# A change to a kernel

A Trainium2 kernel in raw Bass. Each change is traced through the code before it is run; then its result is given, and at the end why.

## The inputs

The reference program's inputs, by name, type and shape:

~~~text
L0_attn_x: float32 [4, 1024, 128]
L0_attn_Wq: float32 [128, 128]
L0_attn_bq: float32 [128]
L0_attn_Wk: float32 [128, 128]
L0_attn_bk: float32 [128]
L0_attn_Wv: float32 [128, 128]
L0_attn_bv: float32 [128]
L0_ffn_Wqkv: float32 [6, 128, 3072]
L0_ffn_q_scale: float32 [6, 64]
L0_ffn_k_scale: float32 [6, 64]
L0_ffn_Wo: float32 [6, 1024, 128]
L0_ffn_ln_g: float32 [6, 128]
L0_ffn_ln_b: float32 [6, 128]
L0_ffn_W1: float32 [6, 128, 682]
L0_ffn_b1: float32 [6, 682]
L0_ffn_W2: float32 [6, 341, 128]
L0_ffn_b2: float32 [6, 128]
L0_c: float32 [4, 128]
L0_wmod: float32 [128, 768]
~~~

## The kernel

This version passes the check below. Parts that the changes do not touch are left out, as marked.

~~~python
from contextlib import ExitStack
import concourse.bass as bass
from concourse import mybir
F32 = mybir.dt.float32
BF16 = mybir.dt.bfloat16
F32R = mybir.dt.float32r
ALU = mybir.AluOpType
ACT = mybir.ActivationFunctionType
AX = mybir.AxisListType
P = 128
B, S, D = 4, 1024, 128
DEPTH, HEADS, DH, WIN = 6, 16, 64, 32
INNER = HEADS * DH
DFF = int(D * 4 * 2 / 3)
QK_SCALE = 8.0
TOK = B * S
TILES = TOK // P
TPB = S // P
OCT = 8
PAIRS = OCT // 2
UPT = HEADS // OCT
UNITS = TILES * UPT
UNROLL = 4 * UPT
TPI = UNROLL // UPT
STEPS = DEPTH * UNITS
KEYS = 2 * WIN
PITCH = S + 1
HIST = 1
CH = 3
CW = [P, P, DFF - 2 * P]
BLK = 512
BLOCKS = TOK // BLK
NEG = -1.0e30
LNEPS = 1e-5
PARTS = ((0, 0), (0, 1), (1, 0))
RN_SCALE = 256.0
FFN_BANKS = (4, 6, 7)
SECTIONS = ((0, 0), (1, 0), (0, 1), (1, 1), (2, 0), (2, 1))
SECTION_AT = {wo: k for k, wo in enumerate(SECTIONS)}
PIECES = len(SECTIONS) // 2
HALF = 2 * P
NORMS = ((0, 0), (1, 0), (0, 1), (2, 0), (1, 1), (3, 0), (2, 1), (3, 1))
NORM_AT = {bw: n for n, bw in enumerate(NORMS)}
def block_at(step, place):
    b = step // UNROLL - 2
    return b if step % UNROLL == place and 0 <= b < DEPTH * BLOCKS else None
def renewed_at(step, place):
    layer = (step - place) // UNITS
    return layer if (step - place) % UNITS == 0 and 0 < layer < DEPTH else None
def last_block_at(step, place):
    b = block_at(step, place)
    return b - (DEPTH - 1) * BLOCKS if b is not None and b >= (DEPTH - 1) * BLOCKS else None
def is_unit(n):
    return 0 <= n < STEPS
def build(nc, x, w_attn, b_qk, b_v, Wqkv, Wo, W1, W2, cols, b1_cols, gains, c_t, wmod, rot_tab, out):
    ctx = ExitStack()
    with ctx:
        def sb(name, shape, dt=F32):
            return ctx.enter_context(nc.sbuf_tensor(name, shape, dt))
        def shared(name, shape):
            with nc.sbuf_tensor(name, shape, F32) as t:
                return t
        def sem(name):
            return ctx.enter_context(nc.semaphore(name))
        psum = ctx.enter_context(nc.psum_tensor("psum", [P, 8, 512], F32))
        bank = [psum[:, i, :] for i in range(8)]
# ... lines 67 to 127 left out
        with ExitStack() as early:
            rot_raw = early.enter_context(nc.sbuf_tensor("rot_raw", [P, TPB, 2 * 2 * DH], F32))
            qk_gain = early.enter_context(nc.sbuf_tensor("qk_gain", [P, DEPTH, 2 * 2 * DH], F32))
            wraw = early.enter_context(nc.sbuf_tensor("wraw", [P, 2, 2, 512], F32))
            rstage = shared("rstage", [P, 2, TPB, 2 * 2 * DH])
            wstage = early.enter_context(nc.sbuf_tensor("wstage", [P, 2, 2, 2, 512], F32R))
# ... lines 134 to 141 left out
        wsplit = nc.dram_tensor("wsplit", (DEPTH - 1, len(SECTIONS), P, 2 * 512), F32, kind="Internal").ap()
        rsplit = nc.dram_tensor("rsplit", (DEPTH - 1, P, TPB * 2 * 2 * DH), F32, kind="Internal").ap()
# ... lines 144 to 168 left out
        def need(eng, what, value):
            if value > 0:
                eng.wait_ge(s[what], value)
        @block.sync
        def _(sp):
            for b in range(B):
                sp.dma_start(xtok[:, b * TPB:(b + 1) * TPB, :],
                             x[b].rearrange("(t p) d -> p t d", p=P)).then_inc(s["x_in" if b else "x_first"], 16)
            def raw_fetched(j):
                layer, k = j // PIECES, j % PIECES
# ... lines 179 to 197 left out
            def section_renewed(layer, k):
                if layer is None:
                    return
                w, oc = SECTIONS[k]
                if layer == 1 and k == 0:
                    for half in range(2):
                        sp.wait_ge(w_stored[half], 16 * ((DEPTH * PIECES - PIECES + half) // 2))
                sp.wait_ge(s[("projq_ready", "projk_ready", "vp_ready")[w]], layer * UNITS - 1 + oc)
                sp.dma_start(wparts[:, k, :, :].bitcast(F32).rearrange("p h n -> p (h n)"), wsplit[layer - 1, k]).then_inc(wparts_in[k], 16)
            def rotation_renewed(layer, half):
                if layer is None:
                    return
                if layer == 1 and half == 0:
                    sp.wait_ge(r_stored[1], 16 * 3)
                    sp.wait_ge(r_stored[0], 16 * 2)
                sp.wait_ge(s["rotk_ready"], layer * UNITS - (1 - half) * UNROLL)
                sp.dma_start(rot[:, half * TPI:(half + 1) * TPI, :, :, :].rearrange("p t k n d -> p (t k n d)"),
                             rsplit[layer - 1][:, half * TPI * 4 * DH:(half + 1) * TPI * 4 * DH]).then_inc(rot_in[half], 16)
            def output_renewed(layer):
                if layer is None:
                    return
                sp.wait_ge(s["wo_ready"], layer * TILES)
                sp.dma_start(wo[:, :, :].rearrange("p k n -> p (k n)"), Wo[layer]).then_inc(s["wo_in"], 16)
            def x_half(n):
# ... lines 222 to 231 left out
                need(sp, "f_out", n // UNROLL - BLOCKS + 1)
                tile = n // UPT % TILES
                col = tile * P + tile // TPB + HIST
                sp.dma_start(xsh[0:64, k % 2, :], xs_in[0:64, col:col + HALF]).then_inc(xsh_in[k % 2], 16)
                sp.dma_start(xsh[64:P, k % 2, :], xs_in[64:P, col - 1:col - 1 + HALF]).then_inc(xsh_in[k % 2], 16)
            def values_shifted(n):
                if not is_unit(n):
                    return
                tp, oc = n // UPT % 2, n % UPT
                need(sp, "vs_ready", n + 1)
                need(sp, "pv_ready", n - 3)
                sp.dma_start(vsh[WIN:P, tp, oc, :], vtok[0:P - WIN, tp, oc, :]).then_inc(vsh_in[n % 4], 16)
                sp.dma_start(vsh[0:WIN, tp, oc, :], vtok[P - WIN:P, 1 - tp, oc, :]).then_inc(vsh_in[n % 4], 16)
            def ffn_fetched(b):
                if b is None:
                    return
                if b == 0:
                    sp.wait_ge(s["pad_ready"], 1)
                need(sp, "x_mid_ready", b * TPI + TPI)
                need(sp, "f_t2", b)
                col = b % BLOCKS * BLK + b % BLOCKS // 2 + 1
                sp.dma_start(ff_x[0:64], x_mid[0:64, col:col + BLK]).then_inc(s["f_x"], 16)
                sp.dma_start(ff_x[64:P], x_mid[64:P, col - 1:col - 1 + BLK]).then_inc(s["f_x"], 16)
            out_v = out.rearrange("b (k t p) d -> (b k) p t d", t=4, p=P)
            def stored(k):
                if k is None:
                    return
                sp.wait_ge(s["yo_ready"], k + 1)
                sp.dma_start(out_v[k], yout[:, :, :]).then_inc(s["y_sent"], 16)
            for step in range(STEPS + 2 * UNROLL):
                x_half(step)
                section_renewed(renewed_at(step, 0), SECTION_AT[1, 1])
                ffn_fetched(block_at(step, 1))
                values_shifted(step - 4)
                stored(last_block_at(step, 7))
                rotation_renewed(renewed_at(step, -6), 0)
                section_renewed(renewed_at(step, -2), SECTION_AT[0, 0])
                section_renewed(renewed_at(step, -2), SECTION_AT[1, 0])
                section_renewed(renewed_at(step, -1), SECTION_AT[0, 1])
                section_renewed(renewed_at(step, 1), SECTION_AT[2, 0])
                section_renewed(renewed_at(step, 2), SECTION_AT[2, 1])
                rotation_renewed(renewed_at(step, 2), 1)
                output_renewed(renewed_at(step, 6))
            sp.wait_ge(s["y_sent"], 16 * BLOCKS)
        @block.gpsimd
        def _(pool):
            pool.memset(ident[:, :], 0.0).then_inc(s["id_zero"], 1)
            pool.wait_ge(s["id_zero"], 1)
            pool.affine_select(out=ident[:, :], in_=ident[:, :], compare_op=ALU.not_equal, fill=1.0, base=0,
                               pattern=[[-1, P]], channel_multiplier=1).then_inc(s["id_zero"], 1)
            pool.wait_ge(s["id_zero"], 2)
            pool.tensor_copy(ident_bf[:, :], ident[:, :]).then_inc(s["id_ready"], 1)
# ... lines 284 to 301 left out
            def global_inverse(n):
                pool.wait_ge(s["gmv_ready"], n + 1)
                pool.tensor_tensor(vare[:, :], mv[:, :, 1], eps_row[:, :], ALU.add).then_inc(s["gve_step"], 1)
                pool.wait_ge(s["gve_step"], n + 1)
                pool.tensor_tensor(rstd[:, :], vare[:, :], minus_half[:, :], ALU.pow).then_inc(s["grstd_ready"], 1)
# ... lines 307 to 330 left out
            pool.wait_ge(s["gxn_ready"], 2)
            for layer in range(4, DEPTH):
                rotary_gains(layer)
            done = 0
# ... lines 335 to 341 left out
            for half in range(2):
                pool.wait_ge(w_stored[half], 16 * ((DEPTH * PIECES - PIECES + half) // 2))
            pool.memset(kT[:, :, 0:WIN], 0.0)
            pool.memset(vtok[:, 1, :, :], 0.0).then_inc(s["overlays_set"], 1)
            def x_low(n):
                if not is_unit(n) or n % 4:
                    return
                h = n // 4 % 2
                part = (slice(None), slice(2 * h, 2 * h + 2), slice(None))
                pool.wait_ge(s["xhi_ready"], n // 4 + 1)
                pool.tensor_tensor(xlo[part], xsh[:, h, :].rearrange("p (a n) -> p a n", n=P), xhi[part].bitcast(F32),
                                   ALU.subtract).then_inc(s["xs_ready"], 1)
            x_low(0)
            global_inverse(2 * B - 1)
            pool.wait_ge(s["go_ready"], B * TPB)
            pool.memset(x_mid[:, 0:B * PITCH:PITCH], 0.0).then_inc(s["pad_ready"], 1)
            def rotated(n):
                if not is_unit(n):
                    return
                need(pool, "rotq_ready", n + 1)
                need(pool, "rotk_ready", n + 1)
                need(pool, "qkr_ready", n)
                pool.tensor_tensor(qks[:, :, :], rcos, rsin, ALU.add).then_inc(s["add_ready"], 1)
            def normed(n):
                if not is_unit(n):
                    return
                need(pool, "add_ready", n + 1)
                need(pool, "rn_ready", n + 1)
                need(pool, "trk_ready", n - 1)
                pool.tensor_tensor(qkr[:, n % 2, :, :], qks[:, :, :], rnorm[:, :].unsqueeze(2).to_broadcast([P, 2 * OCT, DH]),
                                   ALU.mult).then_inc(s["qkr_ready"], 1)
            def probabilities(n):
                if not is_unit(n):
                    return
                need(pool, "ri_ready", n + 1)
                need(pool, "pt_ready", n)
                pool.tensor_tensor(probn[:, :, :], prob[:, n % 2, :, :], psumr[:, n % 2, 1, :].unsqueeze(2).to_broadcast([P, OCT, KEYS]),
                                   ALU.mult).then_inc(s["pn_ready"], 1)
            for step in range(STEPS + 2 * UNROLL):
                if step:
                    x_low(step)
                probabilities(step - 5)
                rotated(step - 1)
                normed(step - 1)
        @block.scalar
        def _(act):
            act.preload_act_table_set("natural_log_exp_and_others")
            act.dma_start(c_col[:, :], c_t).then_inc(s["small_in"], 16)
            act.dma_start(wmod_sb[:, :], wmod).then_inc(s["small_in"], 16)
            act.dma_start(wa[:, :, :], w_attn).then_inc(s["small_in"], 16)
            act.dma_start(bqk_col[:, :], b_qk).then_inc(s["small_in"], 16)
            act.dma_start(bv_row[:, :], b_v.to_broadcast([P, D])).then_inc(s["small_in"], 16)
            act.dma_start(rot_raw[:, :, :].rearrange("p t n -> p (t n)"), rot_tab.rearrange("p t k n d -> p (t k n d)")).then_inc(s["gain_in"], 16)
            act.dma_start(qk_gain[:, :, :].rearrange("p l n -> p (l n)"),
                          gains.to_broadcast([P, DEPTH * 4 * DH])).then_inc(s["gain_in"], 16)
            act.dma_start(vec_cols[:, :, :], cols).then_inc(s["const_in"], 16)
            act.dma_start(b1_col[:, :, :, :], b1_cols).then_inc(s["const_in"], 16)
# ... lines 399 to 408 left out
            def normed_second(b, half):
                act.wait_ge(s["gtr_ready"], NORM_AT[b, 1] * 2 + half + 1)
                col = b * PITCH + HIST + half * 512
                act.activation(xs_in[:, col:col + 512], bank[5 if b == B - 1 and half else 7], ACT.Identity,
                               scale=mod_col[:, 4, b:b + 1], bias=mod_col[:, 3, b:b + 1]).then_inc(s["gout_ready"], 1)
            def projected(b, n):
# ... lines 415 to 435 left out
            for b in range(B):
# ... lines 437 to 439 left out
                for i in range(TPB):
# ... lines 441 to 448 left out
                    if i == 7 and b + 1 < B:
                        for n in range(4):
                            projected(b + 1, n)
            def attended(n):
                if not is_unit(n):
                    return
                tp, oc = n // UPT % 2, n % UPT
                need(act, "pv_ready", n + 1)
                need(act, "wo_ready", n // UPT - 1)
                act.activation(aoT[:, tp, oc * PAIRS:(oc + 1) * PAIRS, :].rearrange("p a (h n) -> p a h n", h=2),
                               psum[:, 6:8, 0:256].rearrange("p h (a n) -> p a h n", n=64), ACT.Copy).then_inc(s["aot_ready"], 1)
            def inverse_norm(n):
                if not is_unit(n):
                    return
                need(act, "sg_ready", n + 1)
                act.activation(lnss[:, :], ssg[:, :], ACT.Ln, scale=RN_SCALE * RN_SCALE).then_inc(s["ln_ready"], 1)
                need(act, "ln_ready", n + 1)
                need(act, "qkr_ready", n)
                act.activation(rnorm[:, :], lnss[:, :], ACT.Exp, scale=-0.5).then_inc(s["rn_ready"], 1)
            def x_high(n):
                if not is_unit(n) or n % 4:
                    return
                k = n // 4
                h = k % 2
                part = (slice(None), slice(2 * h, 2 * h + 2), slice(None))
                act.wait_ge(xsh_in[h], (k // 2 + 1) * 32)
                need(act, "vp_ready", n - 4)
                act.activation(xhi[part], xsh[:, h, :].rearrange("p (a n) -> p a n", n=P), ACT.Copy).then_inc(s["xhi_ready"], 1)
            def square(n, w):
                if not is_unit(n):
                    return
                need(act, ("projq_ready", "projk_ready")[w], n + 1)
                need(act, ("ssq_ready", "ssk_ready")[w], n)
                act.activation(sq[:, w * OCT:(w + 1) * OCT, :], bank[w].rearrange("p (h n) -> p h n", n=DH),
                               ACT.Square).then_inc(s[("sqq_ready", "sqk_ready")[w]], 1)
            def q_turned(n):
                if not is_unit(n):
                    return
                need(act, "trq_ready", n + 1)
                need(act, "sim_ready", n - 1)
                act.activation(qTs[:, n % 2, :, :], bank[2].rearrange("p (a n) -> p a n", a=PAIRS), ACT.Copy).then_inc(s["q_ready"], 1)
            def probabilities_turned(n):
                if not is_unit(n):
                    return
                need(act, "pt_ready", n + 1)
                need(act, "pv_ready", n)
                act.activation(probT[:, :, :], bank[4].rearrange("p (a n) -> p a n", a=PAIRS), ACT.Copy).then_inc(s["pts_ready"], 1)
            def values(n):
                if not is_unit(n):
                    return
                need(act, "vp_ready", n + 1)
                if n >= 2:
                    act.wait_ge(vsh_in[(n - 2) % 4], ((n - 2) // 4 + 1) * 32)
                act.activation(vtok[:, n // UPT % 2, n % UPT, :], bank[5], ACT.Copy).then_inc(s["vs_ready"], 1)
            def k_turned(n):
                if not is_unit(n):
                    return
                tp, oc = n // UPT % 2, n % UPT
                turned = bank[2].rearrange("p (a n) -> p a n", a=PAIRS)
                need(act, "trk_ready", n + 1)
                if tp == 1:
                    kept = keep[:, 0:1] if n // UPT % TPB == TPB - 1 else 1.0
                    act.activation(kT[:, oc * PAIRS:(oc + 1) * PAIRS, 0:WIN], turned[:, :, P - WIN:P], ACT.Identity, scale=kept)
                act.activation(kT[:, oc * PAIRS:(oc + 1) * PAIRS, WIN + tp * P:WIN + tp * P + P], turned, ACT.Copy).then_inc(s["qk_ready"], 1)
            def mask_seeded(n):
                if not is_unit(n):
                    return
                if n == 0:
                    act.wait_ge(s["bits_set"], 1)
                need(act, "sub_ready", n)
                entry = 1 if n // UPT % TPB else 0
                act.activation(bank[3].rearrange("p (a k) -> p a k", a=PAIRS),
                               mask[:, entry:entry + 1, :, :].rearrange("p a b k -> p a (b k)").to_broadcast([P, PAIRS, 2 * KEYS]),
                               ACT.Copy).then_inc(s["seed_ready"], 1)
            def exponential(n):
                if not is_unit(n):
                    return
                need(act, "sub_ready", n + 1)
                need(act, "pn_ready", n - 1)
                act.activation(prob[:, n % 2, :, :], sdiff[:, :, :], ACT.Exp).then_inc(s["p_ready"], 1)
            def ffn_inverse(b):
                if b is None:
                    return
                act.wait_ge(s["f_mv"], b + 1)
                act.activation(fvar[:, :], fmv[:, :, 1], ACT.Ln, bias=eps_row[:, 0:1]).then_inc(s["f_ln"], 1)
                act.wait_ge(s["f_ln"], b + 1)
                need(act, "f_no", b)
                act.activation(frstd[:, :], fvar[:, :], ACT.Exp, scale=-0.5).then_inc(s["f_rs"], 1)
            def ffn_affine(b):
                if b is None:
                    return
                layer = b // BLOCKS
                act.wait_ge(s["f_t2"], b + 1)
                need(act, "f_a", b * CH)
                act.activation(ff_n[:, :], bank[4], ACT.Identity, scale=lng_col[:, layer:layer + 1],
                               bias=lnb_col[:, layer:layer + 1]).then_inc(s["f_xnT"], 1)
            def ffn_gates(b):
                if b is None:
                    return
                act.preload_act_table(ACT.Gelu)
                for ch in range(CH):
                    w = CW[ch]
                    act.wait_ge(s["f_gate"], b * CH + ch + 1)
                    act.activation(gel[0:w, ch, :], bank[FFN_BANKS[ch]][0:w, :], ACT.Gelu,
                                   bias=b1_col[0:w, b // BLOCKS, 1, ch:ch + 1]).then_inc(s["f_gel"], 1)
                act.preload_act_table_set("natural_log_exp_and_others")
            def ffn_renewed(layer):
                if layer is None:
                    return
                act.wait_ge(s["f_y"], layer * BLOCKS)
                act.dma_start(w1[:, :], W1[layer]).then_inc(s["w1_in"], 16)
                act.dma_start(w2[:, :, :].rearrange("p k n -> p (k n)"), W2[layer]).then_inc(s["w2_in"], 16)
            act.wait_ge(s["const_in"], 16 * 2)
            act.preload_act_table_set("natural_log_exp_and_others")
            for step in range(STEPS + 2 * UNROLL):
                ffn_renewed(renewed_at(step, 15))
                mask_seeded(step - 3)
                ffn_inverse(block_at(step, 2))
                x_high(step)
                k_turned(step - 3)
                attended(step - 6)
                ffn_gates(block_at(step, 4))
                ffn_affine(block_at(step, 3))
                exponential(step - 4)
                square(step, 0)
                inverse_norm(step - 1)
                q_turned(step - 2)
                probabilities_turned(step - 5)
                square(step, 1)
                values(step - 3)
                if step == 2:
                    for half in range(2):
                        normed_second(B - 1, half)
        @block.tensor
        def _(pe):
            pe.wait_ge(s["silu_ready"], 1)
            pe.wait_ge(s["small_in"], 16 * 5)
            for k in range(6):
                mm = pe.matmul(bank[0][:, k * B:(k + 1) * B], wmod_sb[:, k * D:(k + 1) * D], silu_t[:, 2, :], start=True, stop=True)
# ... lines 588 to 594 left out
            def norm_turn(b, which, half):
                n = NORM_AT[b, which]
                out = bank[half]
                if which:
                    out = bank[5 if b == B - 1 and half else 7]
                    if half == 0:
                        pe.wait_ge(s["gvt_step"], 2 * min(b + 2, B))
                        pe.wait_ge(s["gout_ready"], 2 * b)
                    elif b < B - 1:
                        pe.wait_ge(s["gout_ready"], 2 * b + 1)
                pe.wait_ge(s["gxn_ready"], n + 1)
                src = xn_last if n == 2 * B - 1 else xn
                for i in range(4):
                    mm = pe.transpose(out[:, i * P:(i + 1) * P], src[:, half * 4 + i, :], ident[:, :])
                mm.then_inc(s["gtr_ready"], 1)
# ... lines 610 to 672 left out
            def project(out, n, w):
                ti, oc = n // UPT % TPI, n % UPT
                if n % UNITS < UPT and n >= UNITS:
                    pe.wait_ge(wparts_in[SECTION_AT[w, oc]], n // UNITS * 16)
                for k, (xp, wp_) in enumerate(PARTS):
                    mm = pe.matmul(out, xparts[xp][:, ti, :], wparts[:, SECTION_AT[w, oc], wp_, :], start=(k == 0), stop=(k == 2))
                return mm
            def projection(n, w):
                if not is_unit(n):
                    return
                if n == 0 and w == 0:
                    pe.wait_ge(s["overlays_set"], 1)
                if n % 4 == 0:
                    pe.wait_ge(s["xs_ready"], n // 4 + 1)
                need(pe, ("rotq_ready", "rotk_ready")[w], n)
                project(bank[w], n, w).then_inc(s[("projq_ready", "projk_ready")[w]], 1)
            def scores(n):
                if not is_unit(n):
                    return
                tp, oc = n // UPT % 2, n % UPT
                need(pe, "qk_ready", n + 1)
                need(pe, "seed_ready", n + 1)
                for a in range(PAIRS):
                    for half in range(2):
                        for w in (2 * half, 2 * half + 1):
                            for r in range(2):
                                c = (a * 2 + half) * KEYS
                                row = w % 2 * 64 + r * WIN
                                mm = pe.matmul(bank[3][row:row + WIN, c:c + KEYS],
                                               qTs[r * 64:r * 64 + 64, n % 2, a, w * WIN:w * WIN + WIN],
                                               kT[r * 64:r * 64 + 64, oc * PAIRS + a, tp * P + w * WIN:tp * P + w * WIN + KEYS],
                                               start=False, stop=(a == PAIRS - 1 and half == 1), skip_group_check=True)
                mm.then_inc(s["sim_ready"], 1)
            def turn_q(n):
                if not is_unit(n):
                    return
                need(pe, "qkr_ready", n + 1)
                need(pe, "qk_ready", n)
                for a in range(PAIRS):
                    mm = pe.transpose(bank[2][:, a * P:(a + 1) * P], qkr[:, n % 2, 2 * a:2 * a + 2, :].rearrange("p h n -> p (h n)"), ident[:, :])
                mm.then_inc(s["trq_ready"], 1)
            def turn_k(n):
                if not is_unit(n):
                    return
                need(pe, "q_ready", n + 1)
                for a in range(PAIRS):
                    mm = pe.transpose(bank[2][:, a * P:(a + 1) * P], qkr[:, n % 2, OCT + 2 * a:OCT + 2 * a + 2, :].rearrange("p h n -> p (h n)"),
                                      ident[:, :])
                mm.then_inc(s["trk_ready"], 1)
            def turn_probabilities(n, *ffn_in_4):
                if not is_unit(n):
                    return
                need(pe, "pn_ready", n + 1)
                need(pe, "pts_ready", n)
                for b, what, value in ffn_in_4:
                    if b is not None:
                        pe.wait_ge(s[what], value(b))
                for a in range(PAIRS):
                    mm = pe.transpose(bank[4][:, a * P:(a + 1) * P], probn[:, 2 * a:2 * a + 2, :].rearrange("p h n -> p (h n)"), ident[:, :])
                mm.then_inc(s["pt_ready"], 1)
            def value_projection(n):
                if not is_unit(n):
                    return
                need(pe, "vs_ready", n)
                if n == 0:
                    pe.wait_ge(s["gout_ready"], 2 * B)
                if n % 2:
                    need(pe, "x_mid_ready", (n - 4 + 1) // UPT)
                project(bank[5], n, 2).then_inc(s["vp_ready"], 1)
            def attend(n, ffn_in_67):
                if not is_unit(n):
                    return
                tp, oc = n // UPT % 2, n % UPT
                pe.wait_ge(vsh_in[n % 4], (n // 4 + 1) * 32)
                need(pe, "pts_ready", n + 1)
                need(pe, "aot_ready", n)
                if ffn_in_67 is not None:
                    pe.wait_ge(s["f_u"], ffn_in_67 * CH + CH)
                for a in range(PAIRS):
                    for w2 in range(2):
                        for r in range(2):
                            for wh in range(2):
                                mm = pe.matmul(bank[6 + wh][r * 64:r * 64 + 64, a * 64 + w2 * WIN:a * 64 + w2 * WIN + WIN],
                                               vwin[w2][wh * 64:wh * 64 + 64, tp, oc, (2 * a + r) * DH:(2 * a + r + 1) * DH],
                                               probT[wh * 64:wh * 64 + 64, a, w2 * 64 + r * WIN:w2 * 64 + r * WIN + WIN],
                                               start=True, stop=True)
                mm.then_inc(s["pv_ready"], 1)
            def output(n):
                if not is_unit(n) or n % UPT == 0:
                    return
                tp, tile = n // UPT % 2, n // UPT
                need(pe, "aot_ready", n + 1)
                need(pe, "vs_ready", min(n + 4, STEPS))
                need(pe, "x_mid_ready", tile)
                if tile % TILES == 0:
                    pe.wait_ge(s["wo_in"], tile // TILES * 16 + 16)
                for k in range(HEADS // 2):
                    mm = pe.matmul(bank[5][:, 0:P], wo[:, k, :], aoT[:, tp, k, :],
                                   start=(k == 0), stop=(k == HEADS // 2 - 1))
                mm.then_inc(s["wo_ready"], 1)
            def ffn_tokens(b):
                if b is None:
                    return
                pe.wait_ge(s["f_x"], b * 32 + 32)
                need(pe, "f_out", b)
                need(pe, "pts_ready", min(b * UNROLL + 2 * UNROLL + 1 - 4, STEPS))
                for i in range(TPI):
                    mm = pe.transpose(bank[4][:, i * P:(i + 1) * P], ff_x[:, i * P:(i + 1) * P], ident[:, :])
                mm.then_inc(s["f_t1"], 1)
            def turned_back(k, step):
                if k is None:
                    return
                pe.wait_ge(s["y_ready"], k + 1)
                need(pe, "pts_ready", min(step - 4, STEPS))
                for i in range(TPI):
                    mm = pe.transpose(bank[4][:, i * P:(i + 1) * P], yT[:, i * P:(i + 1) * P], ident[:, :])
                mm.then_inc(s["y_tr"], 1)
            def ffn_features(b):
                if b is None:
                    return
                pe.wait_ge(s["f_no"], b + 1)
                need(pe, "pts_ready", min(b * UNROLL + 2 * UNROLL + 2 - 4, STEPS))
                for i in range(TPI):
                    mm = pe.transpose(bank[4][:, i * P:(i + 1) * P], ff_x[:, i * P:(i + 1) * P], ident[:, :])
                mm.then_inc(s["f_t2"], 1)
            def ffn_up(b):
                if b is None:
                    return
                step = (b + 2) * UNROLL + 3
                layer = b // BLOCKS
                pe.wait_ge(s["w1_in"], layer * 16 + 16)
                pe.wait_ge(s["f_xnT"], b + 1)
                need(pe, "pts_ready", min(step - 4, STEPS))
                for ch in range(CH):
                    w = CW[ch]
                    if ch == 1:
                        need(pe, "f_u", b * CH)
                        need(pe, "aot_ready", min(step - 4, STEPS))
                    pe.matmul(bank[FFN_BANKS[ch]][0:w, :], w1[:, DFF + ch * P:DFF + ch * P + w], ff_n[:, :],
                              start=True, stop=True).then_inc(s["f_gate"], 1)
                for ch in range(CH):
                    w = CW[ch]
                    pe.wait_ge(s["f_gel"], b * CH + ch + 1)
                    pe.matmul(bank[FFN_BANKS[ch]][0:w, :], w1[:, ch * P:ch * P + w], ff_n[:, :],
                              start=True, stop=True).then_inc(s["f_a"], 1)
            def ffn_down(b):
                if b is None:
                    return
                pe.wait_ge(s["w2_in"], b // BLOCKS * 16 + 16)
                pe.wait_ge(s["f_u"], b * CH + CH)
                need(pe, "pts_ready", min((b + 2) * UNROLL + 4 - 4, STEPS))
                for ch in range(CH):
                    mm = pe.matmul(bank[4], w2[0:CW[ch], ch, :], gel[0:CW[ch], ch, :], start=(ch == 0), stop=(ch == CH - 1))
                mm.then_inc(s["f_y"], 1)
            pe.wait_ge(s["mask_ready"], 10)
            pe.matmul(bank[3].rearrange("p (a k) -> p a k", a=PAIRS), ident_bf[:, :],
                      mask[:, 0:1, :, :].rearrange("p a b k -> p a (b k)").to_broadcast([P, PAIRS, 2 * KEYS]),
                      start=True, stop=True, skip_group_check=True).then_inc(s["bits_set"], 1)
            for step in range(STEPS + 2 * UNROLL):
                projection(step, 0)
                scores(step - 3)
                turn_q(step - 2)
                turn_probabilities(step - 5, (block_at(step, 2), "f_no", lambda b: b + 1), (block_at(step, 3), "f_xnT", lambda b: b + 1),
                                   (block_at(step, 4), "f_u", lambda b: b * CH + 1), (block_at(step, 5), "f_out", lambda b: b + 1),
                                   (last_block_at(step, 7), "yo_ready", lambda k: k + 1))
                projection(step, 1)
                value_projection(step - 3)
                turn_k(step - 2)
                ffn_tokens(block_at(step, 1))
                turned_back(last_block_at(step, 6), step)
                attend(step - 5, block_at(step, 4))
                ffn_features(block_at(step, 2))
                ffn_down(block_at(step, 4))
                output(step - 6)
                ffn_up(block_at(step, 3))
                if step == 2:
                    for half in range(2):
                        norm_turn(B - 1, 1, half)
        @block.vector
        def _(dve):
            norms_done = [0]
            def global_stats(b, first, last):
                n = norms_done[0]
                if first == 0 and n:
                    dve.wait_ge(s["gxn_ready"], n)
                for i in range(first, last):
# ... lines 859 to 864 left out
            def global_normed(b):
                n = norms_done[0]
                dve.wait_ge(s["gmv_ready"], n + 1)
                dve.wait_ge(s["grstd_ready"], n + 1)
                dve.wait_ge(s["gtr_ready"], n * 2)
                dst = xn_last if n == 2 * B - 1 else xn
                for i in range(TPB):
                    ins = dve.tensor_scalar(dst[:, i, :], xtok[:, b * TPB + i, :], mv[:, i, 0:1], rstd[:, i:i + 1], ALU.subtract, ALU.mult)
                ins.then_inc(s["gxn_ready"], 1)
                norms_done[0] += 1
# ... lines 875 to 969 left out
            global_stats(B - 1, 0, TPB)
            def square_sum(n, w):
                if not is_unit(n):
                    return
                need(dve, ("sqq_ready", "sqk_ready")[w], n + 1)
                need(dve, "sg_ready", n)
                dve.tensor_reduce(ssq[:, w * OCT:(w + 1) * OCT, 0], sq[:, w * OCT:(w + 1) * OCT, :], AX.X,
                                  ALU.add).then_inc(s[("ssq_ready", "ssk_ready")[w]], 1)
            def guarded(n):
                if not is_unit(n):
                    return
                need(dve, "ssq_ready", n + 1)
                need(dve, "ssk_ready", n + 1)
                need(dve, "ln_ready", n)
                dve.tensor_reduce(ssg[:, :], ssq[:, :, :], AX.X, ALU.max).then_inc(s["sg_ready"], 1)
            def rotation(n, w):
                if not is_unit(n):
                    return
                H = DH // 2
                ti, layer = n // UPT % TPB, n // UNITS
                if w == 0 and n == 0:
                    dve.wait_ge(s["rot_made"], 1)
                if w == 0 and layer and n % UNITS in (0, UNROLL):
                    dve.wait_ge(rot_in[ti // TPI], layer * 16)
                need(dve, ("sqq_ready", "sqk_ready")[w], n + 1)
                need(dve, "add_ready", n)
                x3 = bank[w].rearrange("p (h d) -> p h d", d=DH)
                def table(k, lo, size):
                    return rot[:, ti, k, w, lo:lo + size].unsqueeze(1).to_broadcast([P, OCT, size])
                rc, rs = rcos[:, w * OCT:(w + 1) * OCT, :], rsin[:, w * OCT:(w + 1) * OCT, :]
                dve.tensor_tensor(rc, x3, table(0, 0, DH), ALU.mult)
                dve.tensor_tensor(rs[:, :, 0:H], x3[:, :, H:DH], table(1, 0, H), ALU.mult)
                dve.tensor_tensor(rs[:, :, H:DH], x3[:, :, 0:H], table(1, H, H), ALU.mult).then_inc(s[("rotq_ready", "rotk_ready")[w]], 1)
            def residual(n):
                if not is_unit(n) or n % UPT == 0:
                    return
                tile = n // UPT % TILES
                col = tile * P + tile // TPB
                need(dve, "wo_ready", n // UPT + 1)
                dve.tensor_tensor(x_mid[:, col + 1:col + 1 + P], bank[5][:, 0:P], xs_in[:, col + HIST:col + HIST + P],
                                  ALU.add).then_inc(s["x_mid_ready"], 1)
            def probability_sum(n):
                if not is_unit(n):
                    return
                need(dve, "p_ready", n + 1)
                need(dve, "pn_ready", n - 1)
                dve.tensor_reduce(psumr[:, n % 2, 0, :], prob[:, n % 2, :, :], AX.X, ALU.add).then_inc(s["sum_ready"], 1)
            def inverse_sum(n):
                if not is_unit(n):
                    return
                need(dve, "sum_ready", n + 1)
                dve.reciprocal(psumr[:, n % 2, 1, :], psumr[:, n % 2, 0, :]).then_inc(s["ri_ready"], 1)
            def row_maximum(n):
                if not is_unit(n):
                    return
                need(dve, "sim_ready", n + 1)
                dve.tensor_reduce(nmax[:, :], bank[3].rearrange("p (a k) -> p a k", k=KEYS), AX.X, ALU.max,
                                  negate=True).then_inc(s["max_ready"], 1)
            def below_maximum(n):
                if not is_unit(n):
                    return
                need(dve, "max_ready", n + 1)
                need(dve, "p_ready", n)
                dve.tensor_tensor(sdiff[:, :, :], bank[3].rearrange("p (a k) -> p a k", k=KEYS),
                                  nmax[:, :].unsqueeze(2).to_broadcast([P, OCT, KEYS]), ALU.add).then_inc(s["sub_ready"], 1)
            def ffn_statistics(b):
                if b is None:
                    return
                dve.wait_ge(s["f_t1"], b + 1)
                need(dve, "f_mv", b)
                for i in range(TPI):
                    dve.bn_stats(fst6[:, i, :], bank[4][:, i * P:(i + 1) * P]).then_inc(s["f_st"], 1)
                for i in range(TPI):
                    dve.wait_ge(s["f_st"], b * TPI + i + 1)
                    if i == 0:
                        need(dve, "f_no", b)
                    ins = dve.bn_aggr(fmv[:, i, :], fst6[:, i, :])
                ins.then_inc(s["f_mv"], 1)
            def ffn_normed(b):
                if b is None:
                    return
                dve.wait_ge(s["f_mv"], b + 1)
                dve.wait_ge(s["f_rs"], b + 1)
                for i in range(TPI):
                    ins = dve.tensor_scalar(ff_x[:, i * P:(i + 1) * P], bank[4][:, i * P:(i + 1) * P], fmv[:, i, 0:1],
                                            frstd[:, i:i + 1], ALU.subtract, ALU.mult)
                ins.then_inc(s["f_no"], 1)
            def ffn_gated(b):
                if b is None:
                    return
                for ch in range(CH):
                    w = CW[ch]
                    dve.wait_ge(s["f_a"], b * CH + ch + 1)
                    dve.scalar_tensor_tensor(out=gel[0:w, ch, :], in0=bank[FFN_BANKS[ch]][0:w, :],
                                             scalar=b1_col[0:w, b // BLOCKS, 0, ch:ch + 1], in1=gel[0:w, ch, :],
                                             op0=ALU.add, op1=ALU.mult).then_inc(s["f_u"], 1)
            def ffn_out(b):
                if b is None:
                    return
                layer, kb = b // BLOCKS, b % BLOCKS
                dve.wait_ge(s["f_y"], b + 1)
                col = kb * BLK + kb // 2 + 1
                dve.scalar_tensor_tensor(out=xs_in[:, col:col + BLK], in0=bank[4], scalar=b2_col[:, layer:layer + 1],
                                         in1=x_mid[:, col:col + BLK], op0=ALU.add, op1=ALU.add).then_inc(s["f_out"], 1)
            def scaled(k):
                if k is None:
                    return
                dve.wait_ge(s["f_out"], (DEPTH - 1) * BLOCKS + k + 1)
                need(dve, "y_tr", k)
                col = k * BLK + k // 2 + HIST
                dve.tensor_scalar(yT[:, :], xs_in[:, col:col + BLK], mod_col[:, 5, k // 2:k // 2 + 1], None, ALU.mult).then_inc(s["y_ready"], 1)
            def added(k):
                if k is None:
                    return
                dve.wait_ge(s["y_tr"], k + 1)
                need(dve, "y_sent", 16 * k)
                dve.tensor_tensor(yout[:, :, :], bank[4].rearrange("p (a d) -> p a d", a=4), xtok[:, k * 4:k * 4 + 4, :],
                                  ALU.add).then_inc(s["yo_ready"], 1)
            dve.wait_ge(s["const_in"], 16 * 2)
            for step in range(STEPS + 2 * UNROLL):
                inverse_sum(step - 5)
                ffn_statistics(block_at(step, 2))
                scaled(last_block_at(step, 6))
                added(last_block_at(step, 7))
                rotation(step - 1, 1)
                ffn_normed(block_at(step, 2))
                square_sum(step - 1, 1)
                ffn_out(block_at(step, 5))
                residual(step - 7)
                guarded(step - 1)
                probability_sum(step - 4)
                ffn_gated(block_at(step, 4))
                row_maximum(step - 3)
                square_sum(step, 0)
                below_maximum(step - 3)
                rotation(step, 0)
                if step == 1:
                    global_normed(B - 1)
def rotary_tables():
    import numpy as np
    f = np.float32
    half = np.arange(0, DH, 2, dtype=f)
    inv_freq = (f(1.0) / np.power(f(10000.0), half / f(DH))).astype(f)
    t = np.arange(S, dtype=f)
    freqs = (t[:, None] * inv_freq[None, :]).astype(f)
# ... lines 1115 to 1123 left out
def kernel(**inputs):
# ... lines 1125 to 1129 left out
    f = _np.float32
    b1 = _np.zeros((2, CH * P, DEPTH), f)
    b1[:, :DFF] = a["b1"].reshape(DEPTH, 2, DFF).transpose(1, 2, 0)
    w2 = _np.zeros((DEPTH, CH * P, D), f)
    w2[:, :DFF] = a["W2"]
# ... lines 1135 to 1154 left out
    for name, v in data.items():
        v = _np.ascontiguousarray(v)
        arrays[name + "_dram"] = v
        args.append(nc.dram_tensor(name + "_dram", v.shape, _mybir.dt.from_np(v.dtype), kind="ExternalInput").ap())
    o = nc.dram_tensor("out_0_dram", (B, S, D), F32, kind="ExternalOutput").ap()
# ... lines 1160 to 1163 left out
~~~

## The check

Each version is built for the chip and then run in the instruction-level simulator with its race detector on. The run must end, and the outputs must be finite and agree with the reference within bounds. A version can fail by a data race, a semaphore race, a deadlock, NaN or inf, wrong values, a read of memory that it has not written, or a refusal by the build. The simulator fills memory that was never written with NaN and refuses most reads of bytes that still belong to an earlier tile. The race detector takes semaphore waits and drains, with what follows from them, as order. Queue order serves between TensorE's matmuls and transposes, except in the row-tile case below; on another engine it does not order a compute instruction's write after an earlier compute instruction's read, whatever the distance. It also counts as data races, when nothing orders them, two engines on one PSUM bank and 32-partition quadrant, reads included; two matmuls from different row tiles of one tiling mode into one bank and quadrant; and two Pool instructions in which different Q7 cores both read or both write the same 16 partitions, the cores being counted from each operand's start partition. A wait on an engine's compute instruction covers its earlier compute instructions. Most reads of SBUF or PSUM bytes last written under another tensor's name are refused, padding included.

## Change 1, to the kernel above

~~~diff
--- before.py
+++ after.py
@@ -42,8 +42,8 @@
 NORMS = ((0, 0), (1, 0), (0, 1), (2, 0), (1, 1), (3, 0), (2, 1), (3, 1))
 NORM_AT = {bw: n for n, bw in enumerate(NORMS)}
 def block_at(step, place):
-    b = step // UNROLL - 2
-    return b if step % UNROLL == place and 0 <= b < DEPTH * BLOCKS else None
+    b = (step - place) // UNROLL - 2
+    return b if (step - place) % UNROLL == 0 and 0 <= b < DEPTH * BLOCKS else None
 def renewed_at(step, place):
     layer = (step - place) // UNITS
     return layer if (step - place) % UNITS == 0 and 0 < layer < DEPTH else None
@@ -258,12 +258,12 @@
                     return
                 sp.wait_ge(s["yo_ready"], k + 1)
                 sp.dma_start(out_v[k], yout[:, :, :]).then_inc(s["y_sent"], 16)
-            for step in range(STEPS + 2 * UNROLL):
+            for step in range(STEPS + 3 * UNROLL):
                 x_half(step)
                 section_renewed(renewed_at(step, 0), SECTION_AT[1, 1])
-                ffn_fetched(block_at(step, 1))
+                ffn_fetched(block_at(step, 2))
                 values_shifted(step - 4)
-                stored(last_block_at(step, 7))
+                stored(last_block_at(step, 10))
                 rotation_renewed(renewed_at(step, -6), 0)
                 section_renewed(renewed_at(step, -2), SECTION_AT[0, 0])
                 section_renewed(renewed_at(step, -2), SECTION_AT[1, 0])
@@ -271,7 +271,7 @@
                 section_renewed(renewed_at(step, 1), SECTION_AT[2, 0])
                 section_renewed(renewed_at(step, 2), SECTION_AT[2, 1])
                 rotation_renewed(renewed_at(step, 2), 1)
-                output_renewed(renewed_at(step, 6))
+                output_renewed(renewed_at(step, 7))
             sp.wait_ge(s["y_sent"], 16 * BLOCKS)
         @block.gpsimd
         def _(pool):
@@ -351,7 +351,6 @@
                 pool.wait_ge(s["xhi_ready"], n // 4 + 1)
                 pool.tensor_tensor(xlo[part], xsh[:, h, :].rearrange("p (a n) -> p a n", n=P), xhi[part].bitcast(F32),
                                    ALU.subtract).then_inc(s["xs_ready"], 1)
-            x_low(0)
             global_inverse(2 * B - 1)
             pool.wait_ge(s["go_ready"], B * TPB)
             pool.memset(x_mid[:, 0:B * PITCH:PITCH], 0.0).then_inc(s["pad_ready"], 1)
@@ -377,12 +376,11 @@
                 need(pool, "pt_ready", n)
                 pool.tensor_tensor(probn[:, :, :], prob[:, n % 2, :, :], psumr[:, n % 2, 1, :].unsqueeze(2).to_broadcast([P, OCT, KEYS]),
                                    ALU.mult).then_inc(s["pn_ready"], 1)
-            for step in range(STEPS + 2 * UNROLL):
-                if step:
-                    x_low(step)
-                probabilities(step - 5)
-                rotated(step - 1)
-                normed(step - 1)
+            for step in range(STEPS + 3 * UNROLL):
+                x_low(step - 2)
+                probabilities(step - 8)
+                rotated(step - 3)
+                normed(step - 3)
         @block.scalar
         def _(act):
             act.preload_act_table_set("natural_log_exp_and_others")
@@ -560,22 +558,22 @@
                 act.dma_start(w2[:, :, :].rearrange("p k n -> p (k n)"), W2[layer]).then_inc(s["w2_in"], 16)
             act.wait_ge(s["const_in"], 16 * 2)
             act.preload_act_table_set("natural_log_exp_and_others")
-            for step in range(STEPS + 2 * UNROLL):
-                ffn_renewed(renewed_at(step, 15))
-                mask_seeded(step - 3)
-                ffn_inverse(block_at(step, 2))
+            for step in range(STEPS + 3 * UNROLL):
+                ffn_renewed(renewed_at(step, 16))
+                mask_seeded(step - 4)
+                square(step - 1, 1)
+                values(step - 4)
+                ffn_inverse(block_at(step, 3))
                 x_high(step)
+                exponential(step - 5)
                 k_turned(step - 3)
-                attended(step - 6)
-                ffn_gates(block_at(step, 4))
                 ffn_affine(block_at(step, 3))
-                exponential(step - 4)
+                attended(step - 7)
+                q_turned(step - 2)
+                ffn_gates(block_at(step, 3))
+                inverse_norm(step - 1)
                 square(step, 0)
-                inverse_norm(step - 1)
-                q_turned(step - 2)
-                probabilities_turned(step - 5)
-                square(step, 1)
-                values(step - 3)
+                probabilities_turned(step - 6)
                 if step == 2:
                     for half in range(2):
                         normed_second(B - 1, half)
@@ -736,8 +734,8 @@
                 need(pe, "vs_ready", n)
                 if n == 0:
                     pe.wait_ge(s["gout_ready"], 2 * B)
-                if n % 2:
-                    need(pe, "x_mid_ready", (n - 4 + 1) // UPT)
+                if n % 2 == 0:
+                    need(pe, "x_mid_ready", (n - 4) // UPT)
                 project(bank[5], n, 2).then_inc(s["vp_ready"], 1)
             def attend(n, ffn_in_67):
                 if not is_unit(n):
@@ -762,7 +760,7 @@
                     return
                 tp, tile = n // UPT % 2, n // UPT
                 need(pe, "aot_ready", n + 1)
-                need(pe, "vs_ready", min(n + 4, STEPS))
+                need(pe, "vs_ready", min(n + 5, STEPS))
                 need(pe, "x_mid_ready", tile)
                 if tile % TILES == 0:
                     pe.wait_ge(s["wo_in"], tile // TILES * 16 + 16)
@@ -775,7 +773,7 @@
                     return
                 pe.wait_ge(s["f_x"], b * 32 + 32)
                 need(pe, "f_out", b)
-                need(pe, "pts_ready", min(b * UNROLL + 2 * UNROLL + 1 - 4, STEPS))
+                need(pe, "pts_ready", min(b * UNROLL + 2 * UNROLL + 2 - 5, STEPS))
                 for i in range(TPI):
                     mm = pe.transpose(bank[4][:, i * P:(i + 1) * P], ff_x[:, i * P:(i + 1) * P], ident[:, :])
                 mm.then_inc(s["f_t1"], 1)
@@ -783,7 +781,7 @@
                 if k is None:
                     return
                 pe.wait_ge(s["y_ready"], k + 1)
-                need(pe, "pts_ready", min(step - 4, STEPS))
+                need(pe, "pts_ready", min(step - 5, STEPS))
                 for i in range(TPI):
                     mm = pe.transpose(bank[4][:, i * P:(i + 1) * P], yT[:, i * P:(i + 1) * P], ident[:, :])
                 mm.then_inc(s["y_tr"], 1)
@@ -791,7 +789,6 @@
                 if b is None:
                     return
                 pe.wait_ge(s["f_no"], b + 1)
-                need(pe, "pts_ready", min(b * UNROLL + 2 * UNROLL + 2 - 4, STEPS))
                 for i in range(TPI):
                     mm = pe.transpose(bank[4][:, i * P:(i + 1) * P], ff_x[:, i * P:(i + 1) * P], ident[:, :])
                 mm.then_inc(s["f_t2"], 1)
@@ -802,12 +799,12 @@
                 layer = b // BLOCKS
                 pe.wait_ge(s["w1_in"], layer * 16 + 16)
                 pe.wait_ge(s["f_xnT"], b + 1)
-                need(pe, "pts_ready", min(step - 4, STEPS))
+                need(pe, "pts_ready", min(step - 6, STEPS))
                 for ch in range(CH):
                     w = CW[ch]
                     if ch == 1:
                         need(pe, "f_u", b * CH)
-                        need(pe, "aot_ready", min(step - 4, STEPS))
+                        need(pe, "aot_ready", min(step - 6, STEPS))
                     pe.matmul(bank[FFN_BANKS[ch]][0:w, :], w1[:, DFF + ch * P:DFF + ch * P + w], ff_n[:, :],
                               start=True, stop=True).then_inc(s["f_gate"], 1)
                 for ch in range(CH):
@@ -820,7 +817,7 @@
                     return
                 pe.wait_ge(s["w2_in"], b // BLOCKS * 16 + 16)
                 pe.wait_ge(s["f_u"], b * CH + CH)
-                need(pe, "pts_ready", min((b + 2) * UNROLL + 4 - 4, STEPS))
+                need(pe, "pts_ready", min((b + 2) * UNROLL + 7 - 5, STEPS))
                 for ch in range(CH):
                     mm = pe.matmul(bank[4], w2[0:CW[ch], ch, :], gel[0:CW[ch], ch, :], start=(ch == 0), stop=(ch == CH - 1))
                 mm.then_inc(s["f_y"], 1)
@@ -828,23 +825,22 @@
             pe.matmul(bank[3].rearrange("p (a k) -> p a k", a=PAIRS), ident_bf[:, :],
                       mask[:, 0:1, :, :].rearrange("p a b k -> p a (b k)").to_broadcast([P, PAIRS, 2 * KEYS]),
                       start=True, stop=True, skip_group_check=True).then_inc(s["bits_set"], 1)
-            for step in range(STEPS + 2 * UNROLL):
+            for step in range(STEPS + 3 * UNROLL):
+                turn_q(step - 2)
                 projection(step, 0)
-                scores(step - 3)
-                turn_q(step - 2)
-                turn_probabilities(step - 5, (block_at(step, 2), "f_no", lambda b: b + 1), (block_at(step, 3), "f_xnT", lambda b: b + 1),
-                                   (block_at(step, 4), "f_u", lambda b: b * CH + 1), (block_at(step, 5), "f_out", lambda b: b + 1),
-                                   (last_block_at(step, 7), "yo_ready", lambda k: k + 1))
+                ffn_up(block_at(step, 3))
+                turn_probabilities(step - 6, (block_at(step, 3), "f_u", lambda b: b * CH + 1), (block_at(step, 8), "f_out", lambda b: b + 1),
+                                   (last_block_at(step, 10), "yo_ready", lambda k: k + 1))
                 projection(step, 1)
                 value_projection(step - 3)
+                ffn_down(block_at(step, 7))
                 turn_k(step - 2)
-                ffn_tokens(block_at(step, 1))
-                turned_back(last_block_at(step, 6), step)
-                attend(step - 5, block_at(step, 4))
+                ffn_tokens(block_at(step, 2))
+                turned_back(last_block_at(step, 9), step)
+                scores(step - 3)
+                attend(step - 6, block_at(step, 3))
+                output(step - 7)
                 ffn_features(block_at(step, 2))
-                ffn_down(block_at(step, 4))
-                output(step - 6)
-                ffn_up(block_at(step, 3))
                 if step == 2:
                     for half in range(2):
                         norm_turn(B - 1, 1, half)
@@ -1086,23 +1082,23 @@
                 dve.tensor_tensor(yout[:, :, :], bank[4].rearrange("p (a d) -> p a d", a=4), xtok[:, k * 4:k * 4 + 4, :],
                                   ALU.add).then_inc(s["yo_ready"], 1)
             dve.wait_ge(s["const_in"], 16 * 2)
-            for step in range(STEPS + 2 * UNROLL):
-                inverse_sum(step - 5)
+            for step in range(STEPS + 3 * UNROLL):
+                square_sum(step - 1, 1)
+                inverse_sum(step - 6)
+                ffn_out(block_at(step, 8))
+                scaled(last_block_at(step, 9))
+                added(last_block_at(step, 10))
+                guarded(step - 1)
+                rotation(step - 1, 1)
+                probability_sum(step - 5)
+                residual(step - 8)
+                row_maximum(step - 4)
+                below_maximum(step - 4)
+                ffn_gated(block_at(step, 3))
+                square_sum(step, 0)
                 ffn_statistics(block_at(step, 2))
-                scaled(last_block_at(step, 6))
-                added(last_block_at(step, 7))
-                rotation(step - 1, 1)
+                rotation(step, 0)
                 ffn_normed(block_at(step, 2))
-                square_sum(step - 1, 1)
-                ffn_out(block_at(step, 5))
-                residual(step - 7)
-                guarded(step - 1)
-                probability_sum(step - 4)
-                ffn_gated(block_at(step, 4))
-                row_maximum(step - 3)
-                square_sum(step, 0)
-                below_maximum(step - 3)
-                rotation(step, 0)
                 if step == 1:
                     global_normed(B - 1)
 def rotary_tables():
~~~

### Trace

1. The diff, hunk by hunk.
 - `block_at`: `place` may now exceed 7, since b = (step-place)//8-2.
 - sync: 24 tail steps; `ffn_fetched` place 1→2, `stored` 7→10, `output_renewed` 6→7.
 - Pool: `x_low(0)` is removed from before the loop; `x_low(step-2)`, `probabilities(step-8)`, `rotated`/`normed(step-3)`.
 - ACT: reordered; `mask_seeded` and `values` at -4, `exponential` -5, `attended` -7, `probabilities_turned` -6, `square(.,1)` at -1, `ffn_inverse` at place 3, `ffn_gates` at 3, `ffn_renewed` at 16.
 - PE: `x_mid_ready` wait in `value_projection` moves to even n; `vs_ready` n+5 in `output`; new `pts_ready`/`aot_ready` constants; one `pts_ready` wait removed from `ffn_features`; calls reordered; `ffn_down` place 7, `ffn_tokens` 2, `turned_back` 9; bank-4 guards on `turn_probabilities` are now f_u at place 3, f_out at 8, yo_ready at 10.
 - DVE: reordered; `ffn_out` 8, `scaled` 9, `added` 10, `ffn_gated` 3.

2. Constants: UNROLL=8, UNITS=64, STEPS=384, 48 FFN blocks, last layer blocks 40..47 (k=0..7). The loop ends at step 407. The last `added`, k=7, is at 8*(47+2)+10 = 402, so every store is issued.

3. Does the later `x_low(0)` deadlock the start? It runs at Pool step 2, after `global_inverse(7)`, which needs gmv_ready 8 from DVE statistics before the DVE loop, and after go_ready 32 (producer left out). DVE step 0 then waits through `sqq_ready` and `projection(0,0)` for xs_ready 1. `x_low(0)` needs only xhi_ready 1 from ACT step 0. The printed lines show no cycle; `global_normed(3)` at DVE step 1 needs only what has run.

4. Do PE and ACT block each other in a middle step t? `scores(t-3)` at PE step t needs `mask_seeded(t-3)`, which ACT issues first at step t+1. ACT step t needs `turn_q(t-2)`, `projection(t,0)`, `turn_probabilities(t-6)` and FFN gates, all earlier than `scores` in PE step t. `mask_seeded(t-3)` needs sub_ready t-3, DVE `below_maximum(t-4)` at step t, whose scores ran at PE step t-1. `ffn_renewed` at 64l+16 waits for `ffn_down` at 64l+15, placed before that step's `scores`. No cycle.

5. Pool: `turn_probabilities(n)` at PE step n+6 needs `probabilities(n)` at Pool step n+8. Before it stand `normed(n+4)` (needs `inverse_norm(n+4)`, ACT n+5) and `x_low(n+6)` (x_high at ACT n+6, which needs vp_ready n+2). Each is available before PE n+6's stalled call. Closes.

6. Bank 5. For odd m, `output(m)` at step m+7 follows `value_projection(m+4)` and waits vs_ready m+5, so ACT has read it. The next projection n=m+5 is even and waits x_mid_ready (n-4)//2 = (m+1)/2, the `residual(m)` increment. The moved parity matches.

7. Banks 2, 3, 6, 7. Bank 2 alternates by qk_ready and q_ready. `seed_ready` waits sub_ready n, and scores wait seed_ready n+1. `ffn_up` at place 3 waits aot_ready t-6, the attend of step t-1; `attend(t-6)` then waits all three f_u. kT: `k_turned(n)` waits trk_ready n+1, and `turn_k(n)` follows `scores(n-2)` on PE. vtok: `values(n)` follows `attended(n-4)`, which waited pv_ready n-3. Closed.

8. Bank 4, middle block at base step T=8(b+2). At T+2, `ffn_tokens` waits pts for index t-6, the last transpose. DVE reads; `ffn_features` waits f_no, and no probability transpose lies between, so the removed wait was not needed. At T+3, `ffn_up` waits f_xnT, and `turn_probabilities` waits f_u b*3+1. At T+7, `ffn_down` waits pts t-5. At T+8, `turn_probabilities` waits f_out. The DVE needs f_rs from ACT step T+3 before `ffn_normed` at T+2; the ACT calls ahead of it need only PE work before `ffn_features`. Closes.

9. Bank 4 in the last layer. At T+9 `turned_back(k)` writes bank 4 with yT transposes; at T+10 DVE `added(k)` reads `bank[4]` and increments yo_ready. T+10 is place 2 of block b+1, so `ffn_tokens(b+1)` writes bank 4 in that same PE step. The yo_ready guard is an argument of `turn_probabilities(step-6)`, placed before `ffn_tokens`. For k=5: step 386, n=380, a unit, so PE waits yo_ready 6 first. Ordered.

10. For k=6 (block 46): `turned_back(6)` at step 393 and `added(6)` at 394. `turn_probabilities(388)` meets `if not is_unit(n): return` ahead of its waits, so yo_ready 7 is never awaited. `ffn_tokens(47)` is also at 394. Does one of its own waits cover `added(6)`?
 - `f_out` 47: `ffn_out(46)`, DVE step 392, earlier than `added(6)`.
 - `pts_ready` min(389,384)=384: ACT work on unit 383, unrelated.
 - `f_x` 48*32: from sync's `ffn_fetched(47)`, which waits x_mid_ready 192 (`residual(383)`, DVE step 391) and f_t2 47 (PE step 386).

11. Could sync order supply it? `stored(6)` waits yo_ready 7. In the old schedule it stood at step 391, before `ffn_fetched(47)` at 393, so f_x followed from `added(6)`. Now both are at sync step 394 and `ffn_fetched(block_at(step, 2))` is printed before `stored(last_block_at(step, 10))`. The fetch therefore does not follow yo_ready 7.

12. Other PE waits between `turned_back(6)` and `ffn_tokens(47)`: at 393 and 394 `turn_q`, projections, `scores`, `attend` and `output` are all past their units; `ffn_up` of block 46 was at 387, `ffn_down` at 391. None remains. The PE may transpose ff_x into bank 4 while `added(6)` reads all 128 partitions of it. y_tr orders only the DVE after the PE. The Trainium skill's PSUM page says TensorE writing and VectorE reading one bank and quadrant together is a collision, and the check counts it as a race.

13. Is f_x early enough for the overlap? The fetch needs only step-391 and step-386 work, and can complete while blocks 46's `ffn_out`, `scaled` and transposes run. The PE then proceeds straight from `turned_back(6)` to `ffn_tokens(47)`. Unordered accesses are present on every schedule.

14. Forecast: the steady state holds and no deadlock is found. Near the end the lost implicit order between `added(6)` and `ffn_tokens(47)` leaves bank 4 written and read by two engines with no wait. Stale output values could follow, but the race is met first.

Verdict before the run: it fails with a data race (chance of passing: 4 in 100).

### Result

The version failed with a data race.

~~~text
PsumBankConflict: PSUM bank conflict (core 0): DVE READ(psum) and the earlier PE WRITE(psum) both use PSUM bank 4, partitions 0-31, and nothing orders them: the earlier instruction is PE instruction #35706 and engine DVE is only synchronized with PE instructions through #35702.
Prior Instruction I-62888 :  PE Matmult out=[dt.float32@psum_set+2432:[[4096, 128], [1, 128]]] in=[dt.float32@ident_set:[[128, 128], [1, 128]], dt.float32@ff_x_set+384:[[512, 128], [1, 128]]] start_tensor_calc=True stop_tensor_calc=True is_transpose=True tile_size=(128, 128) tile_position=(0, 0)  update:S[f_t1]++1
Current Instruction I-76996 : DVE TensorTensor wait:S[y_sent]>=96 out=[dt.float32@yout_set:[[512, 128], [1, 512]]] in=[dt.float32@psum_set+2048:[[4096, 128], [1, 512]], dt.float32@xtok_set+3072:[[4096, 128], [1, 512]]] op=AluOpType.add  update:S[yo_ready]++1
~~~

## Trying a fix

Steps 10 to 12 found it: `y_sent` >= 96 marks `added(6)`; PE #35706, writing `f_t1` at offset 2432 in bank 4, is the last transpose of `ffn_tokens(47)`; #35702 ends `turned_back(6)`. The fetcher itself must wait `yo_ready` 7, because the non-unit return skips the guard.

~~~diff
--- before.py
+++ after.py
@@ -773,4 +773,5 @@
                     return
                 pe.wait_ge(s["f_x"], b * 32 + 32)
+                need(pe, "yo_ready", b - (DEPTH - 1) * BLOCKS)
                 need(pe, "f_out", b)
                 need(pe, "pts_ready", min(b * UNROLL + 2 * UNROLL + 2 - 5, STEPS))
~~~

For block 47 the wait is `yo_ready` 7, after `added(6)`; blocks 41 to 46 ask for 1 to 6, and earlier ones skip it. `added(6)` needs only `turned_back(6)` and `stored(5)`, both earlier, so no cycle appears. The other skipped guards are covered: `ffn_down` waits `f_u`, `turned_back` follows `f_out` through `y_ready`. A fault in the last steps, which the run did not finish, remains the risk. Chance of passing: 93 in 100.

The patched version passed the check.

The run confirms that `yo_ready` >= 7 orders `added(6)` before `ffn_tokens(47)`; it passed in the simulator, the patched version not being run on a chip. The patch cures the fault and keeps the schedule; for blocks 41 to 46 the guard already gave that order. "The fetcher itself must wait" is false: the wait is in `ffn_tokens` on PE, and by reading, placing `stored` before `ffn_fetched` would also serve, which was not run.

## Why change 1 failed

The rule comes from the check and the message: a TensorE write and a VectorE read of one PSUM bank and quadrant need an order.

Before the change the `yo_ready` guard was skipped for this pair too, at unit 386. Sync order protected bank 4: `stored(6)`, at step 391, waited `yo_ready` 7 before `ffn_fetched(47)`, at 393, so `f_x` implied it.

A chip would be exposed to harm: the transposes may replace data that `added(6)` still needs, and the Trainium skill's PSUM page reports wrong reads and a hardware error for such collisions. Not run on a chip.

The trace in hindsight. Steps 10 to 12 decided it, and they hold. Step 3 rested in part on the left-out producer of `go_ready`. In step 14 "stale" is the wrong word: `added(6)` could read values that the transposes wrote later, or values that a collision made wrong.

The patched version, which adds one wait, bears out in the simulator the closings of steps 3 to 8: the later `x_low(0)`, the moved `x_mid_ready` parity and the reordered queues. The trace named no second fault, and the run showed none.

To carry over. When stages of a software pipeline move, check each wait placed inside a call that returns early in the drain steps past the last unit, and, at any step, each order that came only from another queue's call sequence, such as a store's wait that stands before a fetch.
